# A change to a kernel

A Trainium2 kernel in raw Bass for eight cores. Each change is traced through the code before it is run; then its result is given, and at the end why.

## The inputs

From the reference program:

~~~python
kernel_name = 'mk_sandwich_d1_jaxref_r8_811da1'
~~~

The reference program's inputs, by name, type and shape, before any split over the cores:

~~~text
L0_attn_x: float32 [4, 1024, 128]
L0_attn_w_attn: float32 [384, 128]
L0_attn_b_attn: float32 [384]
L0_attn_w_proj: float32 [128, 128]
L0_attn_b_proj: float32 [128]
L0_attn_w_assign: float32 [64, 128]
L0_ffn_ln1_g: float32 [128]
L0_ffn_ln1_b: float32 [128]
L0_ffn_w_qkv: float32 [128, 384]
L0_ffn_b_qkv: float32 [384]
L0_ffn_w_o: float32 [128, 128]
L0_ffn_b_o: float32 [128]
L0_ffn_ln2_g: float32 [128]
L0_ffn_ln2_b: float32 [128]
L0_ffn_gate_w: float32 [128, 8]
L0_ffn_gate_b: float32 [8]
L0_ffn_W1: float32 [8, 128, 512]
L0_ffn_b1: float32 [8, 512]
L0_ffn_W2: float32 [8, 512, 128]
L0_ffn_b2: float32 [8, 128]
~~~

## The kernel

This version passes the check below. Parts that the changes do not touch are left out, as marked.

~~~python
import concourse.bass as bass
from concourse import mybir
from contextlib import ExitStack
P = 128
B, T, C = 4, 1024, 128
CORES = 8
OWN = B * T // CORES
H, D = 16, 8
HG, J = 4, 4
NT, NOWN = T // P, OWN // P
NCL, GS = 64, 32
NTPC = T // NCL
NCPG = GS // NTPC
NG = T // GS
E, DFF = 8, 512
FC = DFF // P
TK = T + NCL
PARTS = 3
PAIRS = [(1, 3), (1, 2), (1, 1), (2, 1), (3, 1), (2, 2)]
ROWS = len(PAIRS) * D
KROWS = ROWS + PARTS
MASK0 = 64
HW = 32
SCALE = float(D) ** -0.5
EPS = 1e-5
NEG = -1e30
fp32 = mybir.dt.float32
bf16 = mybir.dt.bfloat16
ALU = mybir.AluOpType
ACT = mybir.ActivationFunctionType
AX = mybir.AxisListType
def over(ap, n, axis=1):
    a = ap.unsqueeze(axis)
    s = list(a.shape)
    s[axis] = n
    return a.broadcast_to(s)
class Chain:
    def __init__(self, eng, sem):
        self.eng, self.sem, self.n = eng, sem, 0
# ... lines 40 to 45 left out
def program(nc, A, out):
    ctx = ExitStack()
    v = Buffers()
    with ctx:
        def sb(name, shape, dt=fp32):
            return ctx.enter_context(nc.sbuf_tensor(name, shape, dt))
        v.sem = lambda name: ctx.enter_context(nc.semaphore(name))
        dram = lambda name, shape: nc.dram_tensor(name, shape, bf16, kind="Internal").ap()
        v.q_dram = [dram(f"q_parts{s}", [H * D, len(PAIRS), n]) for s, n in ((1, T), (2, OWN))]
        v.k_dram = [dram(f"k_parts{s}", [H * D, len(PAIRS), n]) for s, n in ((1, TK), (2, T))]
        v.ps = ctx.enter_context(nc.psum_tensor("ps", [P, 8, 512], fp32))
        v.ident, v.identb = sb("ident", [P, P]), sb("identb", [P, P], bf16)
        v.X = sb("X", [P, NT, C])
        v.XN = sb("XN", [P, NT, C])
        v.Z = sb("Z", [P, NOWN, C])
        v.hT = sb("hT", [P, T])
        v.Qst = [sb(f"Qst{g}", [P, T // 512, J, 512], bf16) for g in range(HG)]
        v.Q2 = [q[:, 0, :, :].rearrange("p j n -> p (j n)").rearrange("p (h j n) -> p h j n", h=2, j=J) for q in v.Qst]
        v.Kst = [sb(f"Kst{g}", [P, J, TK], bf16) for g in range(HG)]
        v.Vst = sb("Vst", [P, NT, H, HW])
        v.Vcl = sb("Vcl", [P, H // 2, 2 * HW])
        work = sb("work", [P, 2 * (T + TK) + PARTS * (T + TK) // 2])
        place = [0]
# ... lines 69 to 75 left out
        v.ring = [carve(512) for _ in range(8)]
        v.Osb = [carve(512) for _ in range(2)]
        v.rec = carve(4 * J)
# ... lines 79 to 95 left out
        v.sm, v.wT, v.sm2 = sb("sm", [NT, P]), sb("wT", [NT, P]), sb("sm2", [NT, 2, E])
        v.Aw, v.cxT = sb("Aw", [P, NT, P]), sb("cxT", [P, P])
        v.Mneg, v.Mres = ([sb(f"{n}{i}", [P, J * 4]) for i in range(2)] for n in ("Mneg", "Mres"))
        v.Mpart = [sb(f"Mpart{i}", [P, PARTS * J * 4], bf16) for i in range(2)]
        v.MT = [sb(f"MT{i}", [PARTS * J * 4, P], bf16) for i in range(2)]
        v.was = sb("was", [P, NT, C])
        v.Y = v.was
        v.GL, v.red = sb("GL", [P, 6, NOWN, E]), sb("red", [P, 7, NOWN])
        v.EW = sb("EW", [P, NOWN, E])
        v.late = v.sem("late_loaded")
        v.experts_in = v.sem("experts_loaded")
        v.stacked = [[v.sem(f"stack{stage}_{g}_loaded") for g in range(HG)] for stage in (1, 2)]
        v.n_stacked = [0, 0]
        v.kc_stored = v.sem("clusters_parts_stored")
        v.stored = [v.sem(f"parts{stage}_stored") for stage in (1, 2)]
        prepare1(nc, A, v)
        attend(nc, 1, A, v)
        prepare2(nc, v)
        attend(nc, 2, A, v)
        route(nc, v)
        experts(nc, v, out)
def row_stats(dve, chain, v, src, n):
    for t in range(n):
        last = dve.bn_stats(v.stat[:, t, :], src(t))
    chain(last)
    for t in range(n):
        last = dve.bn_aggr(v.mv[:, t, :], v.stat[:, t, :])
# ... lines 123 to 125 left out
def prepare1(nc, A, v):
    S = {n: v.sem(f"p1_{n}") for n in (
# ... lines 128 to 137 left out
    v.n_stacked[0] = 16 * (3 + 2 + 1 + 1)
    Q, KL, KC = v.QF[:, :], v.KF[:, 0:T], v.KF[:, T:TK]
    with nc.Block() as block:
        @block.sync
        def _(sp):
            for n in range(2):
                sp.dma_start(v.X[:, n * 4:n * 4 + 4, :],
                             A["x"].rearrange("(t p) c -> p t c", p=P)[:, n * 4:n * 4 + 4, :]).then_inc(S[f"x{n}"], 16)
            for dst, src in early[0::2]:
                sp.dma_start(dst, src).then_inc(S["early"], 16)
            for g in range(2):
                constant_rows(sp, A, v, g)
            store_all(sp, qd, kd[:, :, 0:T], v, S, v.stored[0], T, T)
        @block.scalar
        def _(act):
            for dst, src in first:
                act.dma_start(dst, src).then_inc(S["first"], 16)
            for dst, src in early[1::2]:
                act.dma_start(dst, src).then_inc(S["early"], 16)
            act.wait_ge(S["aggr"], 1)
            act.activation(v.small[:, 0, :], v.mv[:, :, 1], ACT.Sqrt, bias=v.eps[:, 0:1]).then_inc(S["root"], 1)
            act.activation(v.small[:, 7, 0:1], v.eps[:, 0:1], ACT.Exp)
            act.wait_ge(S["turned"], 1)
            act.activation(v.hT[:, 0:512], v.ps[:, 0, :], ACT.Copy).then_inc(S["hT"], 1)
            act.wait_ge(S["turned"], 2)
            act.activation(v.hT[:, 512:T], v.ps[:, 1, :], ACT.Copy).then_inc(S["hT"], 1)
            act.wait_ge(S["shifted"], 1)
            act.activation(v.wT[:, :], v.sm[:, :], ACT.Exp).then_inc(S["ex"], 1)
            act.wait_ge(S["qf"], 1)
            act.activation(v.Qp[:, 0, :], Q, ACT.Copy).then_inc(S["q1"], 1)
            act.wait_ge(S["kf"], 1)
            act.activation(v.Kp[:, 0, 0:T], KL, ACT.Copy).then_inc(S["k1"], 1)
            act.wait_ge(S["qr"], 1)
            act.activation(v.Qp[:, 1, :], v.QR[:, :], ACT.Copy).then_inc(S["q2"], 1)
            act.wait_ge(S["kr"], 1)
            act.activation(v.Kp[:, 1, 0:T], v.KR[:, 0:T], ACT.Copy).then_inc(S["k2"], 1)
            act.wait_ge(S["cx_ps"], 1)
            act.activation(v.cxT[:, :], v.ps[:, 1, 0:P], ACT.Copy).then_inc(S["cx"], 1)
            for a in range(PARTS):
                act.wait_ge(S["kc1"], a + 1)
                store_part(act, kd[:, :, T:TK], 1, a, v.Kp[:, a, T:TK]).then_inc(v.kc_stored, 16)
        @block.gpsimd
        def _(pool):
            chain = Chain(pool, S["const"])
            chain(pool.memset(v.Vst[:, :, :, D:HW], 0.0))
            chain(pool.memset(v.Vcl[:, :, :], 0.0))
            chain(pool.memset(v.Vst[:, :, :, D:D + 1], 1.0))
            chain(pool.memset(v.Vcl[0:64, :, D:D + 1], 1.0))
            chain(pool.memset(v.Vcl[64:P, :, HW + D:HW + D + 1], 1.0))
            pool.wait_ge(S["q2"], 1)
            pool.tensor_tensor(v.Qp[:, 2, :], v.QR[:, :], v.Qp[:, 1, :], ALU.subtract).then_inc(S["q3"], 1)
# ... lines 189 to 294 left out
    at = [i for i, pair in enumerate(PAIRS) if pair[side] == a + 1]
    step = at[1] - at[0] if len(at) > 1 else 1
    return eng.dma_start(dram[:, at[0]:at[-1] + 1:step, :], over(src, len(at)))
def head_rows(dram, g):
    return dram[g * J * D:(g + 1) * J * D].rearrange("(j d) i n -> (d i) j n", j=J)
# ... lines 300 to 305 left out
def constant_rows(sp, A, v, g):
    qm, km = A["c_qrows"].bitcast(bf16), A["c_krows"].bitcast(bf16)
    for h in range(2):
        sp.dma_start(v.Qst[g][ROWS:P, h, :, :], over(qm[:, h * 512:h * 512 + 512], J)).then_inc(v.stacked[0][g], 16)
    sp.dma_start(v.Kst[g][ROWS:P, :, :], over(km, J)).then_inc(v.stacked[0][g], 16)
def late_loads(A, v):
    return [(v.bvrow[:, 1, :], A["b_v2"].partition_broadcast(P)), (v.w2[:, :], A["w_qkv2"]),
            (v.wp[:, :], A["w_proj"]), (v.wo[:, :], A["w_o"]),
            (v.bprow[:, :], A["b_proj"].partition_broadcast(P)), (v.borow[:, :], A["b_o"].partition_broadcast(P)),
            (v.gw[:, :], A["gate_w"]),
            (v.gbrow[:, :], A["gate_b"].partition_broadcast(P)), (v.iota[:, :], A["c_iota"]),
            (v.b1T[:, :, :], A["b1T"]), (v.b2b[:, :, :].rearrange("p e c -> p (e c)"), A["b2"].partition_broadcast(P))]
def expert_loads(A, v):
    return [(v.W1[:, :, :], A["W1"].rearrange("e p f -> p e f")),
            (v.W2[:, :, :, :].rearrange("p e f c -> p (e f) c"), A["W2"].rearrange("e (f p) c -> p (e f) c", p=P))]
def attend(nc, stage, A, v):
    S = {n: v.sem(f"a{stage}_{n}") for n in (
        "s1_full", "s1_free", "chain", "split", "turn", "mt", "rows0", "rows1", "s2_full", "exp", "av", "osb",
        "over", "normed")}
    full = stage == 2
    UNITS = 2 * HG
    QU = (OWN if full else T) // 2
    TILES = QU // P
    M = J * TILES
    PIECES = M if full else TILES
    CHUNKS = NT * J * QU // 512 if full else 2 + TILES
    START = PIECES + 3 if full else PIECES + 4
    LEAD = PIECES + 7 if full else 2 * PIECES + 2
    SPACED = (0, 1, 1, 2)
    TURN_AFTER, LAST_TURN_AFTER = (3, 3) if full else (2, 1)
    OVER_AFTER = 2 if full else 1
    LAG, GROUP = (8, 2) if full else (3, 1)
    RING = len(v.ring)
    SLOTS = 2
    place = lambda u: (u // 2, u % 2)
    queries = [v.Q2[g] if full else v.Qst[g] for g in range(HG)]
    def order():
        steps, waiting, due = [], [], []
        pieces = 0
        def look_ahead(want, c=0):
            nonlocal pieces
            while pieces < min(want, UNITS * PIECES):
                steps.append(("piece", pieces // PIECES, pieces % PIECES))
                pieces += 1
                if pieces == PIECES:
                    steps.append(("turn", 0, 0))
                elif pieces % PIECES == TURN_AFTER and pieces > 2 * PIECES:
                    steps.append(("turn", pieces // PIECES - 1, 0))
                if pieces == UNITS * PIECES:
                    due.append((c + LAST_TURN_AFTER, "turn", UNITS - 1, 0))
        def values(n):
            for w in waiting[:n]:
                steps.append(("av", *w))
                if w[1] == CHUNKS - 1:
                    steps.append(("copy", w[0], 0))
                    due.append((w[0] * CHUNKS + w[1] + LAG + OVER_AFTER, "over", w[0], 0))
            del waiting[:n]
        look_ahead(START)
        for c in range(UNITS * CHUNKS):
            steps.append(("chunk", c // CHUNKS, c % CHUNKS))
            waiting.append((c // CHUNKS, c % CHUNKS))
            look_ahead(LEAD + (c // 4 * 2 + SPACED[c % 4] if full else (c + 1) * PIECES // CHUNKS), c)
            if len(waiting) >= LAG:
                values(GROUP)
            for event in sorted(due):
                if event[0] <= c:
                    due.remove(event)
                    steps.append(event[1:])
        values(len(waiting))
        steps.extend(event[1:] for event in sorted(due))
        return steps
    STEPS = order()
    late, heavy = late_loads(A, v), expert_loads(A, v)
    v.n_late = 16 * len(late)
    with nc.Block() as block:
        @block.sync
        def _(sp):
            def load(g):
                for h in range(2):
                    half = head_rows(v.q_dram[stage - 1], g)[:, :, h * QU:h * QU + QU]
                    sp.dma_start(queries[g][0:ROWS, h, :, :], half).then_inc(v.stacked[stage - 1][g], 16)
                sp.dma_start(v.Kst[g][0:ROWS, :, 0:T], head_rows(v.k_dram[stage - 1][:, :, 0:T], g))\
                  .then_inc(v.stacked[stage - 1][g], 16)
                if not full:
                    sp.wait_ge(v.kc_stored, 16 * PARTS)
                    sp.dma_start(v.Kst[g][0:ROWS, :, T:TK], head_rows(v.k_dram[0][:, :, T:TK], g))\
                      .then_inc(v.stacked[0][g], 16)
            sp.wait_ge(v.stored[stage - 1], 16 * 2 * PARTS)
            for g in range(2):
                load(g)
            for u in range(UNITS):
                g, h = place(u)
                sp.wait_ge(S["mt"], u + 1)
                sp.dma_start(queries[g][ROWS:KROWS, h, :, :].rearrange("p j (t q) -> p (j t) q", q=P),
                             v.MT[u % SLOTS][0:PARTS * M, :]).then_inc(S[f"rows{u % SLOTS}"], 16)
                if u < HG - 2:
                    if not full:
                        constant_rows(sp, A, v, u + 2)
                    load(u + 2)
                if not full and u == SLOTS:
                    for dst, src in late:
                        sp.dma_start(dst, src).then_inc(v.late, 16)
                if full and u in (3, 5):
                    sp.dma_start(*heavy[u // 2 - 1]).then_inc(v.experts_in, 16)
            for s in range(SLOTS):
                sp.wait_ge(S[f"rows{s}"], 16 * (UNITS // SLOTS))
        def spare_bank(pe, turned, overs):
            for sem, n in (("mt", turned), ("normed", overs)):
                if n:
                    pe.wait_ge(S[sem], n)
        @block.tensor
        def _(pe):
            n1 = n2 = turned = overs = 0
            for kind, u, k in STEPS:
                g, h = place(u)
                Q, K = queries[g][:, h, :, :], v.Kst[g]
                if kind == "piece":
                    if k == 0:
                        pe.wait_ge(v.stacked[stage - 1][g], v.n_stacked[stage - 1])
                    if n1 >= 2:
                        pe.wait_ge(S["s1_free"], n1 - 1)
                    banks = v.ps[:, n1 % 2 * 2:n1 % 2 * 2 + 2, :]
                    if full:
                        t, j = k // J, k % J
                        for n in range(2):
                            last = pe.matmul(banks[:, n, :], Q[:, j, t * P:t * P + P],
                                             K[:, j, n * 512:n * 512 + 512], start=True, stop=True)
                    else:
                        q0, k0 = k * P, h * 512 + k * P
                        for j in range(J):
                            at = j % 2 * (P + NCL)
                            pe.matmul(banks[:, j // 2, at:at + P], Q[:, j, q0:q0 + P], K[:, j, k0:k0 + P],
                                      start=True, stop=True)
                            last = pe.matmul(banks[:, j // 2, at + P:at + P + NCL], Q[:, j, q0:q0 + P],
                                             K[:, j, T:TK], start=True, stop=True)
                    last.then_inc(S["s1_full"], 1)
                    n1 += 1
                elif kind == "turn":
                    pe.wait_ge(S["split"], u + 1)
                    spare_bank(pe, turned, overs)
                    pe.transpose(v.ps[0:PARTS * M, 7, 0:P // 2].bitcast(bf16), v.Mpart[u % SLOTS][:, 0:PARTS * M],
                                 v.identb[:, :])\
                      .then_inc(S["turn"], 1)
                    turned += 1
                elif kind == "chunk":
                    if k == 0:
                        pe.wait_ge(S[f"rows{u % SLOTS}"], 16 * (u // SLOTS + 1))
                    if n2 >= 2:
                        pe.wait_ge(S["exp"], n2 - 1)
                    o = v.ps[:, 4 + n2 % 2, :]
                    if full:
                        kt, j = k // 2, k % 2 * 2
                        for i in range(2):
                            last = pe.matmul(o[:, i * QU:i * QU + QU], K[:, j + i, kt * P:kt * P + P], Q[:, j + i, :],
                                             start=True, stop=True)
                    elif k < 2:
                        for i in range(2):
                            last = pe.matmul(o[64 * i:64 * i + 64, :], K[:, 2 * k + i, T:TK],
                                             Q[:, 2 * k + i, :], start=True, stop=True)
                    else:
                        q0, k0 = (k - 2) * P, h * 512 + (k - 2) * P
                        for j in range(J):
                            last = pe.matmul(o[:, j * P:j * P + P], K[:, j, k0:k0 + P], Q[:, j, q0:q0 + P],
                                             start=True, stop=True)
                    last.then_inc(S["s2_full"], 1)
                    n2 += 1
                elif kind == "av":
                    n = u * CHUNKS + k
                    pe.wait_ge(S["exp"], n + 1)
                    if k == 0 and u >= 1:
                        pe.wait_ge(S["osb"], u)
                    p = v.ring[n % RING]
                    if full:
                        kt = k // 2
                        for i in range(2):
                            j = k % 2 * 2 + i
                            last = pe.matmul(v.ps[HW * j:HW * j + HW, 6, 0:QU], v.Vst[:, kt, g * J + j, :],
                                             p[:, i * QU:i * QU + QU], start=kt == 0, stop=kt == NT - 1)
                    elif k < 2:
                        last = pe.matmul(v.ps[64 * k:64 * k + 64, 6, :], v.Vcl[:, g * 2 + k, :], p[:, :],
                                         start=True, stop=False, skip_group_check=True)
                    else:
# ... lines 488 to 501 left out
        def _(dve):
            chain = Chain(dve, S["chain"])
            n1 = 0
            for kind, u, k in STEPS:
                s = u % SLOTS
                if kind == "piece":
                    if k == 0 and u >= SLOTS:
                        dve.wait_ge(S["turn"], u - SLOTS + 1)
                    dve.wait_ge(S["s1_full"], n1 + 1)
                    banks = v.ps[:, n1 % 2 * 2:n1 % 2 * 2 + 2, :]
                    if full:
                        t, j = k // J, k % J
                        at = j * TILES + t
                        ins = dve.tensor_reduce(v.Mneg[s][:, at:at + 1], banks.rearrange("p a n -> p (a n)"),
                                                AX.X, ALU.max, negate=True)
                    else:
                        ins = dve.tensor_reduce(v.Mneg[s][:, :].rearrange("p (j t) -> p j t", j=J)[:, :, k],
                                                banks[:, :, 0:2 * (P + NCL)].rearrange("p a (j n) -> p a j n", j=2),
                                                AX.X, ALU.max, negate=True)
                    ins.then_inc(S["s1_free"], 1)
                    n1 += 1
                    if k == PIECES - 1:
                        m, r = v.Mneg[s][:, 0:M], v.Mres[s][:, 0:M]
                        part = [v.Mpart[s][:, a * M:a * M + M] for a in range(PARTS)]
                        dve.wait_ge(S["s1_free"], n1)
                        chain(dve.tensor_copy(part[0], m))
                        chain(dve.tensor_tensor(r, m, part[0], ALU.subtract))
                        chain(dve.tensor_copy(part[1], r))
                        dve.tensor_tensor(part[2], r, part[1], ALU.subtract).then_inc(S["split"], 1)
                elif kind == "turn":
                    if u >= SLOTS:
                        dve.wait_ge(S[f"rows{s}"], 16 * (u // SLOTS))
                    dve.wait_ge(S["turn"], u + 1)
                    dve.tensor_copy(v.MT[s][0:PARTS * M, :], v.ps[0:PARTS * M, 7, 0:P // 2].bitcast(bf16))\
                       .then_inc(S["mt"], 1)
                elif kind == "over":
                    g, h = place(u)
                    dve.wait_ge(S["over"], u + 1)
                    heads = v.ps[:, 7, 0:QU].rearrange("p (t j r) -> p t j r", t=TILES, j=J)
                    chain(dve.reciprocal(v.rec[:, 0:M], v.ps[:, 7, 0:QU].rearrange("p (n r) -> p n r", r=HW)[:, :, D]))
                    att = v.XN[:, h * TILES:h * TILES + TILES, g * J * D:(g + 1) * J * D]
                    dve.tensor_tensor(att.rearrange("p t (j d) -> p t j d", j=J), heads[:, :, :, 0:D],
                                      over(v.rec[:, 0:M].rearrange("p (t j) -> p t j", j=J), D, 3), ALU.mult)\
                       .then_inc(S["normed"], 1)
        @block.scalar
        def _(act):
            n = 0
            for kind, u, k in STEPS:
                if kind == "chunk":
                    act.wait_ge(S["s2_full"], n + 1)
                    if n >= RING:
                        act.wait_ge(S["av"], n - RING + 1)
                    act.activation(v.ring[n % RING][:, :], v.ps[:, 4 + n % 2, :], ACT.Exp, scale=SCALE)\
                       .then_inc(S["exp"], 1)
                    n += 1
                elif kind == "copy":
                    act.wait_ge(S["av"], (u + 1) * CHUNKS)
                    if u >= 2:
                        act.wait_ge(S["over"], u - 1)
                    act.activation(v.Osb[u % 2][:, 0:QU], v.ps[:, 6, 0:QU], ACT.Copy).then_inc(S["osb"], 1)
def project(pe, v, t, w):
    return pe.matmul(v.ps[:, t, 0:C], v.hT[:, t * P:t * P + P], w[:, :], start=True, stop=True)
def prepare2(nc, v):
    S = {n: v.sem(f"p2_{n}") for n in (
        "att_turned", "att0", "att1", "y_ps", "y", "z", "chain", "aggr", "root", "norm", "norm_s", "turned", "hT", "hTv",
        "q_ps", "k_ps", "v_ps", "qf", "kf", "q1", "k1",
        "qr", "kr", "q2", "k2", "q3", "k3", "const")}
    qd, kd = v.q_dram[1], v.k_dram[1]
    v.n_stacked[1] = 16 * 3
    Q, QR, K, KR = v.QF[:, 0:OWN], v.QR[:, 0:OWN], v.KF[:, 0:T], v.KR[:, 0:T]
    std, rstd, rz, vz, r2, rr, shift = (v.small[:, k, :] for k in range(7))
    col = lambda k: v.cols[:, k:k + 1]
    with nc.Block() as block:
        @block.tensor
        def _(pe):
            pe.wait_ge(v.late, v.n_late)
            for n in range(2):
                for t in range(n * 4, n * 4 + 4):
# ... lines 580 to 603 left out
        def _(act):
            act.wait_ge(S["att_turned"], 1)
            act.activation(v.hT[:, 0:512], v.ps[:, 6, :], ACT.Copy).then_inc(S["att0"], 1)
            for n, src in ((1, v.mv[:, :, 1]), (2, v.mv[:, :, 1]), (3, vz)):
                act.wait_ge(S["aggr"], n)
                act.activation(std, src, ACT.Sqrt, bias=v.eps[:, 0:1]).then_inc(S["root"], 1)
            act.wait_ge(S["aggr"], 4)
            for t in range(4, NT):
                act.activation(v.XN[:, t, :], v.X[:, t, :], ACT.Identity, bias=shift[:, t:t + 1], scale=rr[:, t:t + 1])\
                   .then_inc(S["norm_s"], 1)
            act.wait_ge(S["turned"], 1)
            act.activation(v.hT[:, 0:512], v.ps[:, 2, :], ACT.Identity, bias=col(v.B1), scale=col(v.G1))\
               .then_inc(S["hT"], 1)
            act.wait_ge(S["qf"], 1)
            act.activation(v.Qp[:, 0, 0:OWN], Q, ACT.Copy).then_inc(S["q1"], 1)
            act.wait_ge(S["kf"], 1)
            act.activation(v.Kp[:, 0, 0:T], K, ACT.Copy).then_inc(S["k1"], 1)
            act.wait_ge(S["qr"], 1)
            act.activation(v.Qp[:, 1, 0:OWN], QR, ACT.Copy).then_inc(S["q2"], 1)
            act.wait_ge(S["kr"], 1)
            act.activation(v.Kp[:, 1, 0:T], KR, ACT.Copy).then_inc(S["k2"], 1)
        @block.gpsimd
        def _(pool):
            chain = Chain(pool, S["const"])
            for g in range(HG):
                chain(pool.memset(v.Qst[g][:, 0, :, :].bitcast(fp32), 0.0))
            pool.wait_ge(S["q2"], 1)
            pool.tensor_tensor(v.Qp[:, 2, 0:OWN], QR, v.Qp[:, 1, 0:OWN], ALU.subtract).then_inc(S["q3"], 1)
            pool.wait_ge(S["z"], NOWN)
            pool.wait_ge(v.late, v.n_late)
            pool.tensor_tensor(v.Z[:, :, :], v.Z[:, :, :], over(v.borow[:, :], NOWN), ALU.add)
        @block.vector
# ... lines 636 to 693 left out
        def _(sp):
            store_all(sp, qd, kd, v, S, v.stored[1], OWN, T)
def route(nc, v):
    S = {n: v.sem(f"r_{n}") for n in (
# ... lines 698 to 702 left out
        def _(pe):
            for t in range(NOWN):
                last = pe.transpose(v.ps[:, 4, t * C:t * C + C], v.XN[:, t, :], v.ident[:, :])
            last.then_inc(S["att_turned"], 1)
            pe.wait_ge(S["att"], 1)
            for t in range(NOWN):
                project(pe, v, t, v.wo).then_inc(S["y_ps"], 1)
            for t in range(NOWN):
                pe.wait_ge(S["norm"], t + 1)
                last = pe.transpose(v.ps[:, 5, t * C:t * C + C], v.XN[:, t, :], v.ident[:, :])
            last.then_inc(S["turned"], 1)
        @block.scalar
        def _(act):
            act.wait_ge(S["att_turned"], 1)
            act.activation(v.hT[:, 0:OWN], v.ps[:, 4, :], ACT.Copy).then_inc(S["att"], 1)
            act.wait_ge(S["aggr"], 1)
            act.activation(std, v.mv[:, 0:NOWN, 1], ACT.Sqrt, bias=v.eps[:, 0:1]).then_inc(S["root"], 1)
            act.wait_ge(S["turned"], 1)
            act.activation(v.hT[:, 0:OWN], v.ps[:, 5, :], ACT.Identity, bias=col(v.B2), scale=col(v.G2))\
               .then_inc(S["hT"], 1)
        @block.vector
        def _(dve):
            chain = Chain(dve, S["chain"])
            for t in range(NOWN):
                dve.wait_ge(S["y_ps"], t + 1)
                dve.tensor_tensor(v.Z[:, t, :], v.Z[:, t, :], v.ps[:, t, 0:C], ALU.add).then_inc(S["added"], 1)
                if t >= 1:
                    dve.wait_ge(S["added"], t)
                    dve.bn_stats(v.stat[:, t - 1, :], v.Z[:, t - 1, :])
            dve.wait_ge(S["added"], NOWN)
            chain(dve.bn_stats(v.stat[:, NOWN - 1, :], v.Z[:, NOWN - 1, :]))
            for t in range(NOWN):
                last = dve.bn_aggr(v.mv[:, t, :], v.stat[:, t, :])
            last.then_inc(S["aggr"], 1)
            dve.wait_ge(S["root"], 1)
            chain(dve.reciprocal(rstd, std))
            for t in range(NOWN):
                dve.tensor_scalar(v.XN[:, t, :], v.Z[:, t, :], v.mv[:, t, 0:1], rstd[:, t:t + 1],
                                  ALU.subtract, ALU.mult).then_inc(S["norm"], 1)
def experts(nc, v, out):
    S = {n: v.sem(f"e_{n}") for n in (
# ... lines 744 to 781 left out
        def _(act):
            for e in range(E):
                if e == 1:
                    act.wait_ge(S["delta"], 1)
                    act.activation(v.red[:, 4, :], v.red[:, 3, :], ACT.Exp).then_inc(S["ex"], 1)
                if e >= 2:
                    act.wait_ge(S["out_ps"], e - 1)
                for f in range(FC):
                    act.wait_ge(S["hid_ps"], e * FC + f + 1)
                    act.activation(v.hid[e % 2 * FC + f][:, :], v.ps[:, f, :], ACT.Relu, bias=v.b1T[:, e, f:f + 1])\
                       .then_inc(S["relu"], 1)
            act.wait_ge(S["aggr"], 1)
            act.activation(std, v.mv[:, 0:NOWN, 1], ACT.Sqrt, bias=v.eps[:, 0:1]).then_inc(S["root"], 1)
# ... lines 795 to 856 left out
        def _(sp):
            sp.wait_ge(S["fin"], NOWN)
            sp.dma_start(out.rearrange("(t p) c -> p t c", p=P), v.Z[:, :, :]).then_inc(S["stored"], 16)
            sp.wait_ge(S["stored"], 16)
def constants(half):
# ... lines 862 to 864 left out
    def table(pos):
# ... lines 866 to 868 left out
        return np.ascontiguousarray(np.tile(a, (1, H)).T)
# ... lines 870 to 882 left out
    return {
# ... lines 884 to 888 left out
        "c_iota": np.tile(np.arange(E, dtype=f), (P, 1)),
# ... lines 890 to 892 left out
def kernel(**inputs):
# ... lines 894 to 910 left out
        b, half = core // 2, core % 2
# ... lines 912 to 917 left out
    A = {n[3:]: nc.dram_tensor(n, x.shape, mybir.dt.from_np(x.dtype), kind="ExternalInput").ap()
         for n, x in maps[0].items()}
    out = nc.dram_tensor("out_dram", (OWN, C), fp32, kind="ExternalOutput").ap()
# ... lines 921 to 924 left out
~~~

## The check

Each version is built for the chip and then run in the instruction-level simulator with its race detector on. The run must end, and the outputs must be finite and agree with the reference within bounds. A version can fail by a data race, a semaphore race, a deadlock, NaN or inf, wrong values, a read of memory that it has not written, or a refusal by the build. The simulator fills memory that was never written with NaN and refuses most reads of bytes that still belong to an earlier tile. The race detector takes semaphore waits and drains, with what follows from them, as order. Queue order serves between TensorE's matmuls and transposes, except in the row-tile case below; on another engine it does not order a compute instruction's write after an earlier compute instruction's read, whatever the distance. It also counts as data races, when nothing orders them, two engines on one PSUM bank and 32-partition quadrant, reads included; two matmuls from different row tiles of one tiling mode into one bank and quadrant; and two Pool instructions in which different Q7 cores both read or both write the same 16 partitions, the cores being counted from each operand's start partition. A wait on an engine's compute instruction covers its earlier compute instructions. Most reads of SBUF or PSUM bytes last written under another tensor's name are refused, padding included.

## Change 1, to the kernel above

~~~diff
--- before.py
+++ after.py
@@ -1,3 +1,4 @@
+import struct
 import concourse.bass as bass
 from concourse import mybir
 from contextlib import ExitStack
@@ -24,6 +25,7 @@
 SCALE = float(D) ** -0.5
 EPS = 1e-5
 NEG = -1e30
+TWO_ONES = struct.unpack("f", struct.pack("I", 0x3F803F80))[0]
 fp32 = mybir.dt.float32
 bf16 = mybir.dt.bfloat16
 ALU = mybir.AluOpType
@@ -60,8 +62,9 @@
         v.Z = sb("Z", [P, NOWN, C])
         v.hT = sb("hT", [P, T])
         v.Qst = [sb(f"Qst{g}", [P, T // 512, J, 512], bf16) for g in range(HG)]
-        v.Q2 = [q[:, 0, :, :].rearrange("p j n -> p (j n)").rearrange("p (h j n) -> p h j n", h=2, j=J) for q in v.Qst]
         v.Kst = [sb(f"Kst{g}", [P, J, TK], bf16) for g in range(HG)]
+        v.Q2 = [q[:, 0, 0:2, :].rearrange("p j n -> p (j n)") for q in v.Qst]
+        v.K2 = [k[:, :, :].rearrange("p j n -> p (j n)")[:, 0:2 * T].rearrange("p (j n) -> p j n", j=2) for k in v.Kst]
         v.Vst = sb("Vst", [P, NT, H, HW])
         v.Vcl = sb("Vcl", [P, H // 2, 2 * HW])
         work = sb("work", [P, 2 * (T + TK) + PARTS * (T + TK) // 2])
@@ -96,6 +99,7 @@
         v.sm, v.wT, v.sm2 = sb("sm", [NT, P]), sb("wT", [NT, P]), sb("sm2", [NT, 2, E])
         v.Aw, v.cxT = sb("Aw", [P, NT, P]), sb("cxT", [P, P])
         v.Mneg, v.Mres = ([sb(f"{n}{i}", [P, J * 4]) for i in range(2)] for n in ("Mneg", "Mres"))
+        v.Mhalf = [sb(f"Mhalf{i}", [P, 2, J * 4]) for i in range(2)]
         v.Mpart = [sb(f"Mpart{i}", [P, PARTS * J * 4], bf16) for i in range(2)]
         v.MT = [sb(f"MT{i}", [PARTS * J * 4, P], bf16) for i in range(2)]
         v.was = sb("was", [P, NT, C])
@@ -109,9 +113,9 @@
         v.kc_stored = v.sem("clusters_parts_stored")
         v.stored = [v.sem(f"parts{stage}_stored") for stage in (1, 2)]
         prepare1(nc, A, v)
-        attend(nc, 1, A, v)
+        attend1(nc, A, v)
         prepare2(nc, v)
-        attend(nc, 2, A, v)
+        attend2(nc, A, v)
         route(nc, v)
         experts(nc, v, out)
 def row_stats(dve, chain, v, src, n):
@@ -318,27 +322,23 @@
 def expert_loads(A, v):
     return [(v.W1[:, :, :], A["W1"].rearrange("e p f -> p e f")),
             (v.W2[:, :, :, :].rearrange("p e f c -> p (e f) c"), A["W2"].rearrange("e (f p) c -> p (e f) c", p=P))]
-def attend(nc, stage, A, v):
-    S = {n: v.sem(f"a{stage}_{n}") for n in (
+def attend1(nc, A, v):
+    S = {n: v.sem(f"a1_{n}") for n in (
         "s1_full", "s1_free", "chain", "split", "turn", "mt", "rows0", "rows1", "s2_full", "exp", "av", "osb",
         "over", "normed")}
-    full = stage == 2
     UNITS = 2 * HG
-    QU = (OWN if full else T) // 2
+    QU = T // 2
     TILES = QU // P
     M = J * TILES
-    PIECES = M if full else TILES
-    CHUNKS = NT * J * QU // 512 if full else 2 + TILES
-    START = PIECES + 3 if full else PIECES + 4
-    LEAD = PIECES + 7 if full else 2 * PIECES + 2
-    SPACED = (0, 1, 1, 2)
-    TURN_AFTER, LAST_TURN_AFTER = (3, 3) if full else (2, 1)
-    OVER_AFTER = 2 if full else 1
-    LAG, GROUP = (8, 2) if full else (3, 1)
+    PIECES = TILES
+    CHUNKS = 2 + TILES
+    START = PIECES + 4
+    TURN_AFTER, LAST_TURN_AFTER = 2, 1
+    OVER_AFTER = 1
+    LAG = 3
     RING = len(v.ring)
     SLOTS = 2
     place = lambda u: (u // 2, u % 2)
-    queries = [v.Q2[g] if full else v.Qst[g] for g in range(HG)]
     def order():
         steps, waiting, due = [], [], []
         pieces = 0
@@ -364,9 +364,9 @@
         for c in range(UNITS * CHUNKS):
             steps.append(("chunk", c // CHUNKS, c % CHUNKS))
             waiting.append((c // CHUNKS, c % CHUNKS))
-            look_ahead(LEAD + (c // 4 * 2 + SPACED[c % 4] if full else (c + 1) * PIECES // CHUNKS), c)
+            look_ahead(2 * PIECES + 2 + (c + 1) * PIECES // CHUNKS, c)
             if len(waiting) >= LAG:
-                values(GROUP)
+                values(1)
             for event in sorted(due):
                 if event[0] <= c:
                     due.remove(event)
@@ -375,38 +375,34 @@
         steps.extend(event[1:] for event in sorted(due))
         return steps
     STEPS = order()
-    late, heavy = late_loads(A, v), expert_loads(A, v)
+    late = late_loads(A, v)
     v.n_late = 16 * len(late)
     with nc.Block() as block:
         @block.sync
         def _(sp):
             def load(g):
                 for h in range(2):
-                    half = head_rows(v.q_dram[stage - 1], g)[:, :, h * QU:h * QU + QU]
-                    sp.dma_start(queries[g][0:ROWS, h, :, :], half).then_inc(v.stacked[stage - 1][g], 16)
-                sp.dma_start(v.Kst[g][0:ROWS, :, 0:T], head_rows(v.k_dram[stage - 1][:, :, 0:T], g))\
-                  .then_inc(v.stacked[stage - 1][g], 16)
-                if not full:
-                    sp.wait_ge(v.kc_stored, 16 * PARTS)
-                    sp.dma_start(v.Kst[g][0:ROWS, :, T:TK], head_rows(v.k_dram[0][:, :, T:TK], g))\
-                      .then_inc(v.stacked[0][g], 16)
-            sp.wait_ge(v.stored[stage - 1], 16 * 2 * PARTS)
+                    half = head_rows(v.q_dram[0], g)[:, :, h * QU:h * QU + QU]
+                    sp.dma_start(v.Qst[g][0:ROWS, h, :, :], half).then_inc(v.stacked[0][g], 16)
+                sp.dma_start(v.Kst[g][0:ROWS, :, 0:T], head_rows(v.k_dram[0][:, :, 0:T], g))\
+                  .then_inc(v.stacked[0][g], 16)
+                sp.wait_ge(v.kc_stored, 16 * PARTS)
+                sp.dma_start(v.Kst[g][0:ROWS, :, T:TK], head_rows(v.k_dram[0][:, :, T:TK], g))\
+                  .then_inc(v.stacked[0][g], 16)
+            sp.wait_ge(v.stored[0], 16 * 2 * PARTS)
             for g in range(2):
                 load(g)
             for u in range(UNITS):
                 g, h = place(u)
                 sp.wait_ge(S["mt"], u + 1)
-                sp.dma_start(queries[g][ROWS:KROWS, h, :, :].rearrange("p j (t q) -> p (j t) q", q=P),
+                sp.dma_start(v.Qst[g][ROWS:KROWS, h, :, :].rearrange("p j (t q) -> p (j t) q", q=P),
                              v.MT[u % SLOTS][0:PARTS * M, :]).then_inc(S[f"rows{u % SLOTS}"], 16)
                 if u < HG - 2:
-                    if not full:
-                        constant_rows(sp, A, v, u + 2)
+                    constant_rows(sp, A, v, u + 2)
                     load(u + 2)
-                if not full and u == SLOTS:
+                if u == SLOTS:
                     for dst, src in late:
                         sp.dma_start(dst, src).then_inc(v.late, 16)
-                if full and u in (3, 5):
-                    sp.dma_start(*heavy[u // 2 - 1]).then_inc(v.experts_in, 16)
             for s in range(SLOTS):
                 sp.wait_ge(S[f"rows{s}"], 16 * (UNITS // SLOTS))
         def spare_bank(pe, turned, overs):
@@ -418,26 +414,20 @@
             n1 = n2 = turned = overs = 0
             for kind, u, k in STEPS:
                 g, h = place(u)
-                Q, K = queries[g][:, h, :, :], v.Kst[g]
+                Q, K = v.Qst[g][:, h, :, :], v.Kst[g]
                 if kind == "piece":
                     if k == 0:
-                        pe.wait_ge(v.stacked[stage - 1][g], v.n_stacked[stage - 1])
+                        pe.wait_ge(v.stacked[0][g], v.n_stacked[0])
                     if n1 >= 2:
                         pe.wait_ge(S["s1_free"], n1 - 1)
                     banks = v.ps[:, n1 % 2 * 2:n1 % 2 * 2 + 2, :]
-                    if full:
-                        t, j = k // J, k % J
-                        for n in range(2):
-                            last = pe.matmul(banks[:, n, :], Q[:, j, t * P:t * P + P],
-                                             K[:, j, n * 512:n * 512 + 512], start=True, stop=True)
-                    else:
-                        q0, k0 = k * P, h * 512 + k * P
-                        for j in range(J):
-                            at = j % 2 * (P + NCL)
-                            pe.matmul(banks[:, j // 2, at:at + P], Q[:, j, q0:q0 + P], K[:, j, k0:k0 + P],
-                                      start=True, stop=True)
-                            last = pe.matmul(banks[:, j // 2, at + P:at + P + NCL], Q[:, j, q0:q0 + P],
-                                             K[:, j, T:TK], start=True, stop=True)
+                    q0, k0 = k * P, h * 512 + k * P
+                    for j in range(J):
+                        at = j % 2 * (P + NCL)
+                        pe.matmul(banks[:, j // 2, at:at + P], Q[:, j, q0:q0 + P], K[:, j, k0:k0 + P],
+                                  start=True, stop=True)
+                        last = pe.matmul(banks[:, j // 2, at + P:at + P + NCL], Q[:, j, q0:q0 + P],
+                                         K[:, j, T:TK], start=True, stop=True)
                     last.then_inc(S["s1_full"], 1)
                     n1 += 1
                 elif kind == "turn":
@@ -453,12 +443,7 @@
                     if n2 >= 2:
                         pe.wait_ge(S["exp"], n2 - 1)
                     o = v.ps[:, 4 + n2 % 2, :]
-                    if full:
-                        kt, j = k // 2, k % 2 * 2
-                        for i in range(2):
-                            last = pe.matmul(o[:, i * QU:i * QU + QU], K[:, j + i, kt * P:kt * P + P], Q[:, j + i, :],
-                                             start=True, stop=True)
-                    elif k < 2:
+                    if k < 2:
                         for i in range(2):
                             last = pe.matmul(o[64 * i:64 * i + 64, :], K[:, 2 * k + i, T:TK],
                                              Q[:, 2 * k + i, :], start=True, stop=True)
@@ -475,13 +460,7 @@
                     if k == 0 and u >= 1:
                         pe.wait_ge(S["osb"], u)
                     p = v.ring[n % RING]
-                    if full:
-                        kt = k // 2
-                        for i in range(2):
-                            j = k % 2 * 2 + i
-                            last = pe.matmul(v.ps[HW * j:HW * j + HW, 6, 0:QU], v.Vst[:, kt, g * J + j, :],
-                                             p[:, i * QU:i * QU + QU], start=kt == 0, stop=kt == NT - 1)
-                    elif k < 2:
+                    if k < 2:
                         last = pe.matmul(v.ps[64 * k:64 * k + 64, 6, :], v.Vcl[:, g * 2 + k, :], p[:, :],
                                          start=True, stop=False, skip_group_check=True)
                     else:
@@ -509,16 +488,9 @@
                         dve.wait_ge(S["turn"], u - SLOTS + 1)
                     dve.wait_ge(S["s1_full"], n1 + 1)
                     banks = v.ps[:, n1 % 2 * 2:n1 % 2 * 2 + 2, :]
-                    if full:
-                        t, j = k // J, k % J
-                        at = j * TILES + t
-                        ins = dve.tensor_reduce(v.Mneg[s][:, at:at + 1], banks.rearrange("p a n -> p (a n)"),
-                                                AX.X, ALU.max, negate=True)
-                    else:
-                        ins = dve.tensor_reduce(v.Mneg[s][:, :].rearrange("p (j t) -> p j t", j=J)[:, :, k],
-                                                banks[:, :, 0:2 * (P + NCL)].rearrange("p a (j n) -> p a j n", j=2),
-                                                AX.X, ALU.max, negate=True)
-                    ins.then_inc(S["s1_free"], 1)
+                    dve.tensor_reduce(v.Mneg[s][:, :].rearrange("p (j t) -> p j t", j=J)[:, :, k],
+                                      banks[:, :, 0:2 * (P + NCL)].rearrange("p a (j n) -> p a j n", j=2),
+                                      AX.X, ALU.max, negate=True).then_inc(S["s1_free"], 1)
                     n1 += 1
                     if k == PIECES - 1:
                         m, r = v.Mneg[s][:, 0:M], v.Mres[s][:, 0:M]
@@ -559,6 +531,236 @@
                     if u >= 2:
                         act.wait_ge(S["over"], u - 1)
                     act.activation(v.Osb[u % 2][:, 0:QU], v.ps[:, 6, 0:QU], ACT.Copy).then_inc(S["osb"], 1)
+def attend2(nc, A, v):
+    S = {n: v.sem(f"a2_{n}") for n in (
+        "slot_full", "slot_free", "chain", "chain_pool", "split", "rows0", "rows1", "s2_full", "exp", "av", "osb")}
+    spans = [(0, 0, 256), (0, 256, 256), (1, 0, 512), (2, 0, 512), (3, 0, 256), (3, 256, 256)]
+    UNITS = len(spans)
+    tiles = lambda u: spans[u][2] // P
+    keys = lambda u: 512 // spans[u][2]
+    stack = lambda u: v.Q2[spans[u][0]][:, 2 * spans[u][1]:2 * spans[u][1] + 2 * spans[u][2]].rearrange("p (j n) -> p j n", j=2)
+    loads_of = lambda g: 16 * 2 * (1 + sum(span[0] == g for span in spans))
+    steps_of = lambda u: NT // keys(u) * 2
+    pieces_of = lambda u: tiles(u) * 2 * 2
+    AHEAD, FIRST = 15, 11
+    TURN_AFTER, OVER_AFTER = 3, 1
+    LAG, GROUP = 2, 2
+    RING, BANKS = len(v.ring), 3
+    SLOTS = 2
+    def order():
+        steps, waiting, due = [], [], []
+        pieces = [(u, k) for u in range(UNITS) for k in range(pieces_of(u))]
+        fills = [(u, k) for u in range(UNITS) for k in range(steps_of(u))]
+        done = 0
+        def look_ahead(want, c):
+            nonlocal done
+            while done < min(want, len(pieces)):
+                u, k = pieces[done]
+                steps.append(("piece", u, k))
+                done += 1
+                if k == pieces_of(u) - 1:
+                    due.append((done + (0 if u == 0 else TURN_AFTER), "turn", u, 0))
+                for event in sorted(due):
+                    if event[0] <= done:
+                        due.remove(event)
+                        steps.append(event[1:])
+        look_ahead(FIRST, 0)
+        overs = []
+        for c, (u, k) in enumerate(fills):
+            steps.append(("fill", u, k))
+            waiting.append((u, k))
+            look_ahead(AHEAD + c, c)
+            if done == len(pieces) and due:
+                steps.extend(event[1:] for event in sorted(due))
+                due.clear()
+            if len(waiting) >= LAG + GROUP or c == len(fills) - 1:
+                while len(waiting) >= (LAG + GROUP if c < len(fills) - 1 else 1):
+                    for w in waiting[:GROUP]:
+                        assert w[0] == waiting[0][0]
+                    steps.append(("av", waiting[0][0], waiting[0][1] // GROUP))
+                    last = waiting[GROUP - 1]
+                    del waiting[:GROUP]
+                    if last[1] == steps_of(last[0]) - 1:
+                        steps.append(("copy", last[0], 0))
+                        overs.append((c + OVER_AFTER, last[0]))
+            for at, w in list(overs):
+                if at <= c:
+                    overs.remove((at, w))
+                    steps.append(("over", w, 0))
+        steps.extend(("over", w, 0) for at, w in overs)
+        return steps
+    STEPS = order()
+    slots = [(kind, u) for kind, u, k in STEPS if kind in ("piece", "turn", "over")]
+    turned, normed = ([slots.index((kind, u)) + 1 for u in range(UNITS)] for kind in ("turn", "over"))
+    heavy = expert_loads(A, v)
+    with nc.Block() as block:
+        @block.sync
+        def _(sp):
+            def load(g):
+                for i in range(2):
+                    rows = slice(64 * i, 64 * i + ROWS)
+                    for u in range(UNITS):
+                        if spans[u][0] == g:
+                            q0, nq = spans[u][1:]
+                            sp.dma_start(stack(u)[rows, :, :], head_rows(v.q_dram[1], g)[:, i::2, q0:q0 + nq])\
+                              .then_inc(v.stacked[1][g], 16)
+                    sp.dma_start(v.K2[g][rows, :, :], head_rows(v.k_dram[1], g)[:, i::2, :]).then_inc(v.stacked[1][g], 16)
+            sp.wait_ge(v.stored[1], 16 * 2 * PARTS)
+            for g in range(HG):
+                load(g)
+            sent = [0, 0]
+            for u in range(UNITS):
+                g, q0, nq = spans[u]
+                R = PARTS * 2 * tiles(u)
+                sp.wait_ge(S["slot_free"], turned[u])
+                for i in range(2):
+                    sp.dma_start(stack(u)[64 * i + ROWS:64 * i + KROWS, :, :].rearrange("p j (t q) -> p (j t) q", q=P),
+                                 v.MT[u % SLOTS][i * R:i * R + R, :]).then_inc(S[f"rows{u % SLOTS}"], 16)
+                sent[u % SLOTS] += 32
+                if u in (1, 2):
+                    sp.dma_start(*heavy[u - 1]).then_inc(v.experts_in, 16)
+            for s in range(SLOTS):
+                sp.wait_ge(S[f"rows{s}"], sent[s])
+        slot = lambda n: v.ps[:, n % 2 * 2:n % 2 * 2 + 2, :]
+        rows_in = lambda u: 32 * (u // SLOTS + 1)
+        @block.tensor
+        def _(pe):
+            n1 = n2 = groups = 0
+            def free_slot():
+                if n1 >= 2:
+                    pe.wait_ge(S["slot_free"], n1 - 1)
+                return slot(n1)
+            for kind, u, k in STEPS:
+                g, q0, nq = spans[u]
+                Q, K = stack(u), v.K2[g]
+                if kind == "piece":
+                    if k == 0:
+                        pe.wait_ge(v.stacked[1][g], loads_of(g))
+                    banks = free_slot()
+                    t, jp, half = k // 4, k // 2 % 2, k % 2
+                    for i in range(2):
+                        rows = slice(64 * i, 64 * i + KROWS)
+                        last = pe.matmul(banks[:, i, :], Q[rows, jp, t * P:t * P + P],
+                                         K[rows, jp, half * 512:half * 512 + 512], start=True, stop=True)
+                    last.then_inc(S["slot_full"], 1)
+                    n1 += 1
+                elif kind == "turn":
+                    R = PARTS * 4 * tiles(u)
+                    pe.wait_ge(S["split"], u + 1)
+                    banks = free_slot()
+                    ins = pe.transpose(banks[0:R, 0, 0:P // 2].bitcast(bf16), v.Mpart[u % SLOTS][:, 0:R], v.identb[:, :])
+                    ins.then_inc(S["slot_full"], 1)
+                    n1 += 1
+                elif kind == "fill":
+                    if k == 0:
+                        pe.wait_ge(S[f"rows{u % SLOTS}"], rows_in(u))
+                    if n2 >= 2:
+                        pe.wait_ge(S["exp"], n2 - 1)
+                    jp, kt = k % 2, k // 2 * keys(u)
+                    for a in range(keys(u)):
+                        for i in range(2):
+                            rows = slice(64 * i, 64 * i + KROWS)
+                            last = pe.matmul(v.ps[:, 4 + (n2 + i) % BANKS, a * nq:a * nq + nq],
+                                             K[rows, jp, (kt + a) * P:(kt + a) * P + P], Q[rows, jp, :],
+                                             start=True, stop=True)
+                    last.then_inc(S["s2_full"], 1)
+                    n2 += 2
+                elif kind == "av":
+                    groups += 1
+                    pe.wait_ge(S["exp"], 4 * groups)
+                    if k == 0 and u >= 1:
+                        pe.wait_ge(S["osb"], u)
+                    for a in range(keys(u)):
+                        kt = k * keys(u) + a
+                        for j in range(J):
+                            p = v.ring[(4 * (groups - 1) + j) % RING]
+                            last = pe.matmul(v.ps[HW * j:HW * j + HW, 7, 0:nq], v.Vst[:, kt, g * J + j, :],
+                                             p[:, a * nq:a * nq + nq], start=kt == 0, stop=kt == NT - 1)
+                    last.then_inc(S["av"], 1)
+                elif kind == "over":
+                    pe.wait_ge(S["osb"], u + 1)
+                    banks = free_slot()
+                    for t in range(tiles(u)):
+                        last = pe.transpose(banks[:, 0, t * P:t * P + P], v.Osb[u % 2][:, t * P:t * P + P], v.ident[:, :])
+                    last.then_inc(S["slot_full"], 1)
+                    n1 += 1
+        @block.vector
+        def _(dve):
+            chain = Chain(dve, S["chain"])
+            n1 = 0
+            for kind, u, k in STEPS:
+                s = u % SLOTS
+                g, q0, nq = spans[u]
+                if kind not in ("piece", "turn", "over"):
+                    continue
+                banks = slot(n1)
+                n1 += 1
+                if kind == "piece":
+                    t, jp, half = k // 4, k // 2 % 2, k % 2
+                    if k == 0 and u >= SLOTS:
+                        dve.wait_ge(S["split"], u - SLOTS + 1)
+                    dve.wait_ge(S["slot_full"], n1)
+                    highest = v.Mhalf[s][:, half, 0:4 * tiles(u)].rearrange("p (i j t) -> p i j t", i=2, j=2)[:, :, jp, t]
+                    dve.tensor_reduce(highest, banks, AX.X, ALU.max, negate=True).then_inc(S["slot_free"], 1)
+                elif kind == "turn":
+                    R = PARTS * 4 * tiles(u)
+                    if u >= SLOTS:
+                        dve.wait_ge(S[f"rows{s}"], rows_in(u - SLOTS))
+                    dve.wait_ge(S["slot_full"], n1)
+                    dve.tensor_copy(v.MT[s][0:R, :], banks[0:R, 0, 0:P // 2].bitcast(bf16)).then_inc(S["slot_free"], 1)
+                elif kind == "over":
+                    M = J * tiles(u)
+                    dve.wait_ge(S["slot_full"], n1)
+                    o = banks[:, 0, 0:nq]
+                    heads = o.rearrange("p (t j r) -> p t j r", t=tiles(u), j=J)
+                    chain(dve.reciprocal(v.rec[:, 0:M], o.rearrange("p (n r) -> p n r", r=HW)[:, :, D]))
+                    t0 = q0 // P
+                    att = v.XN[:, t0:t0 + tiles(u), g * J * D:(g + 1) * J * D]
+                    dve.tensor_tensor(att.rearrange("p t (j d) -> p t j d", j=J), heads[:, :, :, 0:D],
+                                      over(v.rec[:, 0:M].rearrange("p (t j) -> p t j", j=J), D, 3), ALU.mult)\
+                       .then_inc(S["slot_free"], 1)
+        @block.gpsimd
+        def _(pool):
+            chain = Chain(pool, S["chain_pool"])
+            n1 = 0
+            for kind, u, k in STEPS:
+                if kind not in ("piece", "turn", "over"):
+                    continue
+                n1 += 1
+                if kind == "piece" and k == pieces_of(u) - 1:
+                    s, M = u % SLOTS, 4 * tiles(u)
+                    m, r = v.Mneg[s][:, 0:M], v.Mres[s][:, 0:M]
+                    by_part = v.Mpart[s][:, 0:PARTS * M].rearrange("p (i a n) -> p i a n", i=2, a=PARTS)
+                    part = [by_part[:, :, a, :] for a in range(PARTS)]
+                    two = lambda ap: ap.rearrange("p (i n) -> p i n", i=2)
+                    pool.wait_ge(S["slot_free"], n1)
+                    if u >= SLOTS:
+                        pool.wait_ge(S["slot_free"], turned[u - SLOTS])
+                    chain(pool.tensor_tensor(m, v.Mhalf[s][:, 0, 0:M], v.Mhalf[s][:, 1, 0:M], ALU.min))
+                    chain(pool.tensor_copy(part[0], two(m)))
+                    chain(pool.tensor_tensor(two(r), two(m), part[0], ALU.subtract))
+                    chain(pool.tensor_copy(part[1], two(r)))
+                    pool.tensor_tensor(part[2], two(r), part[1], ALU.subtract).then_inc(S["split"], 1)
+        @block.scalar
+        def _(act):
+            n = groups = 0
+            for kind, u, k in STEPS:
+                if kind == "fill":
+                    act.wait_ge(S["s2_full"], n // 2 + 1)
+                    for i in range(2):
+                        if n >= RING:
+                            act.wait_ge(S["av"], (n - RING) // 4 + 1)
+                        act.activation(v.ring[n % RING][:, :], v.ps[:, 4 + n % BANKS, :], ACT.Exp, scale=SCALE)\
+                           .then_inc(S["exp"], 1)
+                        n += 1
+                elif kind == "av":
+                    groups += 1
+                elif kind == "copy":
+                    nq = spans[u][2]
+                    act.wait_ge(S["av"], groups)
+                    if u >= 2:
+                        act.wait_ge(S["slot_free"], normed[u - 2])
+                    act.activation(v.Osb[u % 2][:, 0:nq], v.ps[:, 7, 0:nq], ACT.Copy).then_inc(S["osb"], 1)
 def project(pe, v, t, w):
     return pe.matmul(v.ps[:, t, 0:C], v.hT[:, t * P:t * P + P], w[:, :], start=True, stop=True)
 def prepare2(nc, v):
@@ -567,7 +769,6 @@
         "q_ps", "k_ps", "v_ps", "qf", "kf", "q1", "k1",
         "qr", "kr", "q2", "k2", "q3", "k3", "const")}
     qd, kd = v.q_dram[1], v.k_dram[1]
-    v.n_stacked[1] = 16 * 3
     Q, QR, K, KR = v.QF[:, 0:OWN], v.QR[:, 0:OWN], v.KF[:, 0:T], v.KR[:, 0:T]
     std, rstd, rz, vz, r2, rr, shift = (v.small[:, k, :] for k in range(7))
     col = lambda k: v.cols[:, k:k + 1]
@@ -626,7 +827,8 @@
         def _(pool):
             chain = Chain(pool, S["const"])
             for g in range(HG):
-                chain(pool.memset(v.Qst[g][:, 0, :, :].bitcast(fp32), 0.0))
+                chain(pool.memset(v.Q2[g].bitcast(fp32), 0.0))
+                chain(pool.memset(v.K2[g][3 * HW:P, :, :].bitcast(fp32), TWO_ONES))
             pool.wait_ge(S["q2"], 1)
             pool.tensor_tensor(v.Qp[:, 2, 0:OWN], QR, v.Qp[:, 1, 0:OWN], ALU.subtract).then_inc(S["q3"], 1)
             pool.wait_ge(S["z"], NOWN)
~~~

### Trace

1. The diff in order.
 - `TWO_ONES` is the fp32 word 0x3F803F80, two bf16 ones.
 - `v.Q2` becomes a flat [128, 1024] view of each `Qst`. `v.K2` is a [128, 2, 1024] view of each `Kst`.
 - `v.Mhalf` adds two [128, 2, 16] fp32 tensors.
 - `attend` splits into `attend1` (the old non-full arms) and a new `attend2`.
 - `attend2` has six spans, slots in banks 0-3, scores in banks 4-6 and values in bank 7. Its semaphores are `slot_full`, `slot_free`, `chain`, `chain_pool`, `split`, `rows0/1`, `s2_full`, `exp`, `av` and `osb`. Pool takes over the splitting.
 - `prepare2` drops `n_stacked[1]`, and its Pool memsets now cover `Q2` and rows 96-127 of `K2`.

2. `attend1`. With full false the old constants were START = PIECES + 4, LEAD = 2 * PIECES + 2, LAG, GROUP = 3, 1, and turns 2 and 1. The new text writes the same values, and `queries[g]` was `v.Qst[g]`. `late` is still loaded at u == 2. Nothing changes in behaviour.

3. Operand bytes in `attend2`: who writes the rows the matmuls read? ROWS = 48 and KROWS = 51, so matmuls read rows 0-50 and 64-114.
 - `load` fills rows 0-47 and 64-111.
 - K rows 48-50 hold what `constant_rows` put into `Kst[ROWS:P]` in stage 1, under the same tensor name; the table's contents are left out.
 - K rows 112-114 come from `memset(v.K2[g][3 * HW:P ...], TWO_ONES)`, which starts at partition 96.
 - Q rows are zeroed by `memset(v.Q2[g].bitcast(fp32), 0.0)` and later receive the MT rows.
 
 1024 bf16 make 512 fp32 words, so the bitcast fits. All operands have a writer.

4. Load counts. Group 0 has two spans: for each i, two query DMAs and one key DMA, 6 in all, or 96. `loads_of(0)` = 16 * 2 * (1 + 2) = 96. Group 1 has 4 DMAs, 64, and `loads_of(1)` = 64. The counts agree.

5. PSUM banks. Do two row tiles meet in one bank? A piece writes row tile 0 to its slot's first bank and row tile 64 to the second. A fill writes item n to bank 4 + n % 3: n2 = 0 uses 4, 5; n2 = 2 uses 6, 4 after `exp >= 1`; n2 = 4 uses 5, 6 after `exp >= 3`. Bank 4 therefore changes row tile only after ACT has read item 0. In general items n2-3 and n2-2 are freed by `exp >= n2 - 1`. Slots are reused after `slot_free >= n1 - 1`, which covers item n1-2. No conflict arises here.

6. The Pool split. For unit 0 it waits `slot_free >= n1` with n1 counting all slot users so far, so both `Mhalf` halves are written. Taking the min of two negated maxima is right. From unit 2 it also waits for `turned[u - SLOTS]`, so the transpose of the old `Mpart` is finished. DVE overwrites `Mhalf[s]` only after `split >= u - 1`. Columns run (i, a, j, t); R = 6 * tiles rows per i match the [3, 2 * tiles, 128] destination. At four tiles MT uses 48 rows, its full height.

7. Step order and waits: does every turn come before the fill that needs it on PE's queue? The fill says `if k == 0: pe.wait_ge(S[f"rows{u % SLOTS}"], rows_in(u))`. The rows come from SP after `sp.wait_ge(S["slot_free"], turned[u])`, so DVE must have copied the result of PE's `turn` of that same unit.
 
 Counts, with NT = 8:
 - `pieces_of` = 4 * tiles = 8, 8, 16, 16, 8, 8; cumulative 8, 16, 32, 48, 56, 64.
 - `steps_of` = NT // keys * 2 = 8, 8, 16, 16, 8, 8; fills of unit u begin at c = 0, 8, 16, 32, 48, 56.
 
 A turn is due at `done + (0 if u == 0 else TURN_AFTER)`, hence at done = 8, 19, 35, 51, 59 for units 0-4. The last, due at 67, is flushed by `if done == len(pieces) and due`.

8. Running `order`.
 - `look_ahead(FIRST, 0)` makes 11 pieces and emits turn 0 at done = 8. Fill 0 comes after it.
 - After fill c, `look_ahead(AHEAD + c, c)` brings done to 15 + c. Before fill c = 8, done is 15 + 7 = 22; turn 1 was due at 19 and has been emitted. Unit 1 is in order.
 - Before fill c = 16, done is 15 + 15 = 30. Unit 2 needs 32 pieces and turn 2 needs done = 35, reached only after fill c = 20.
 
 So PE's program has `("fill", 2, 0)` ahead of the last two pieces of unit 2 and of `("turn", 2, 0)`.

9. Can anything else satisfy that wait? `rows_in(2)` = 32 * (2 // 2 + 1) = 64 on `rows0`. Unit 0 supplies 2 * 16 = 32. The other 32 are issued by SP for u = 2, after `slot_free >= turned[2]`. `slot_free` is incremented only by DVE, once per slot item, each after `slot_full >= n1` from PE. `turned[2]` counts turn 2 itself, which PE has not reached. The flush for finished pieces does not help, since done is 30 and not 64. The MATMULs stand behind PE's own wait, and PE runs its list in program order. The Trainium skill says matmuls start and complete in program order and that only LDWEIGHTS is pulled ahead, so the later turn cannot overtake. PE waits for SP, SP for DVE, and DVE for PE.

10. The remaining parts, briefly. Unit 3 has the same shape: before c = 32, done is 46, short of 51. ACT's ring wait at n = 8, `av >= 1`, is fed by the first av of unit 0, which is emitted after four fills; it needs `exp >= 4` only. `Osb` reuse waits for `normed[u - 2]`. In bank 7, av of unit u starts after `osb >= u`. None of these yields a fault met before the stop in step 9.

11. Weighing. The printed operands are supported by their writers, and no earlier unordered pair was found in the changed lines. The cycle at the first fill of unit 2 follows from constants alone and holds on every schedule. Left-out lines of `prepare2` and `store_all` could not alter the step list, which is printed whole. The forecast is a run that stops in `attend2` with PE on `rows0 >= 64`.

Verdict before the run: it deadlocks (chance of passing: 3 in 100).

### Result

The version was refused by the build.

~~~text
AssertionError: tensor_tensor on nc.gpsimd: min with in0 dt.float32, in1 dt.float32 and out dt.float32 has no Pool-engine datapath: with a floating-point out the Pool engine runs only pow, or add, subtract and mult on floating-point inputs (neuron-cc: NCC_IBIR766 "the Pool engine only supports pow/add/subtract/mult for float TensorTensor", or NCC_IXCG966 / NCC_IXCG083 when in0 is a 32- or 64-bit integer); use nc.vector.tensor_tensor
  line 1123, in kernel: program(nc, A, out)
  line 118, in program: attend2(nc, A, v)
  line 722, in attend2: @block.gpsimd
  line 739, in _: chain(pool.tensor_tensor(m, v.Mhalf[s][:, 0, 0:M], v.Mhalf[s][:, 1, 0:M], ALU.min))
~~~

## Trying a fix

The build refuses Pool's `tensor_tensor(m, ..., ALU.min)` at line 739: with float output Pool's `tensor_tensor` runs only pow, add, subtract and mult. Change 1 put there the merge of the two negated half maxima. DVE must do it after the last reduction's `slot_free`, and signal Pool; the split stays on Pool. No other printed Pool operation uses min. Step 8's cycle stands behind the refusal: turns 2 and 3 are due at 35 and 51 pieces, while 30 and 46 exist before fills 16 and 32, so `AHEAD` must be 20. Also, overs 3, 4 and 5 take adjacent slots. PE's `n1 - 1` leaves out the preceding over, so the next reciprocal may overwrite `v.rec` while the multiply reads it. A wait for `normed[u - 1]` orders them.

~~~diff
--- before.py
+++ after.py
@@ -534,5 +534,6 @@
 def attend2(nc, A, v):
     S = {n: v.sem(f"a2_{n}") for n in (
-        "slot_full", "slot_free", "chain", "chain_pool", "split", "rows0", "rows1", "s2_full", "exp", "av", "osb")}
+        "slot_full", "slot_free", "chain", "chain_pool", "merged", "split", "rows0", "rows1", "s2_full", "exp", "av",
+        "osb")}
     spans = [(0, 0, 256), (0, 256, 256), (1, 0, 512), (2, 0, 512), (3, 0, 256), (3, 256, 256)]
     UNITS = len(spans)
@@ -543,5 +544,5 @@
     steps_of = lambda u: NT // keys(u) * 2
     pieces_of = lambda u: tiles(u) * 2 * 2
-    AHEAD, FIRST = 15, 11
+    AHEAD, FIRST = 20, 11
     TURN_AFTER, OVER_AFTER = 3, 1
     LAG, GROUP = 2, 2
@@ -703,4 +704,9 @@
                     highest = v.Mhalf[s][:, half, 0:4 * tiles(u)].rearrange("p (i j t) -> p i j t", i=2, j=2)[:, :, jp, t]
                     dve.tensor_reduce(highest, banks, AX.X, ALU.max, negate=True).then_inc(S["slot_free"], 1)
+                    if k == pieces_of(u) - 1:
+                        M = 4 * tiles(u)
+                        dve.wait_ge(S["slot_free"], n1)
+                        dve.tensor_tensor(v.Mneg[s][:, 0:M], v.Mhalf[s][:, 0, 0:M], v.Mhalf[s][:, 1, 0:M], ALU.min)\
+                           .then_inc(S["merged"], 1)
                 elif kind == "turn":
                     R = PARTS * 4 * tiles(u)
@@ -711,4 +717,6 @@
                 elif kind == "over":
                     M = J * tiles(u)
+                    if u >= 1:
+                        dve.wait_ge(S["slot_free"], normed[u - 1])
                     dve.wait_ge(S["slot_full"], n1)
                     o = banks[:, 0, 0:nq]
@@ -723,9 +731,5 @@
         def _(pool):
             chain = Chain(pool, S["chain_pool"])
-            n1 = 0
             for kind, u, k in STEPS:
-                if kind not in ("piece", "turn", "over"):
-                    continue
-                n1 += 1
                 if kind == "piece" and k == pieces_of(u) - 1:
                     s, M = u % SLOTS, 4 * tiles(u)
@@ -734,8 +738,7 @@
                     part = [by_part[:, :, a, :] for a in range(PARTS)]
                     two = lambda ap: ap.rearrange("p (i n) -> p i n", i=2)
-                    pool.wait_ge(S["slot_free"], n1)
+                    pool.wait_ge(S["merged"], u + 1)
                     if u >= SLOTS:
                         pool.wait_ge(S["slot_free"], turned[u - SLOTS])
-                    chain(pool.tensor_tensor(m, v.Mhalf[s][:, 0, 0:M], v.Mhalf[s][:, 1, 0:M], ALU.min))
                     chain(pool.tensor_copy(part[0], two(m)))
                     chain(pool.tensor_tensor(two(r), two(m), part[0], ALU.subtract))
~~~

DVE runs the float min, and `merged` orders it before Pool's split. Reuse of `Mhalf` and `Mneg` two units later already waits for `split`. With `AHEAD` at 20, 35 and 51 pieces stand before fills 16 and 32, so each turn precedes its fill and every wait looks backward. One semaphore is added. The left-out layout of `work`, and the earlier weight loads, could still hide an overlap, which keeps some doubt. Chance of passing: 77 in 100.

The patched version passed the check.

The run confirms the three repairs together, not on a chip; the `AHEAD` and `normed[u - 1]` hunks were not tested alone. The patch cures the refusal, and gives up Pool's share of the merge. "`AHEAD` must be 20" is too strict: any value of 20 or more puts each turn before its fill, and 17 would do with `TURN_AFTER` at 0. The forecast guesses at the layout of `work`.

## Why change 1 failed

The operand types decide the case: `v.Mneg` and `v.Mhalf` come from `sb` without a dtype, so output and both inputs are `fp32`. The rule on Pool's operations comes from the message, and it is applied while the kernel is built, before anything can run. Before change 1, one Vector reduction took the maximum over both banks, so no min was needed.

On a chip. The build refuses this version, so no program exists and nothing reaches a chip.

The trace in hindsight. Step 6 missed the cause. Its arithmetic holds, since the min of two negated maxima is the negated maximum, but it did not ask whether Pool takes `ALU.min` on fp32. Step 11 then forecast a run that stops, where no run could start. The dtype and the `pool.` prefix were both printed.

The cycle of steps 7 to 9 recounts correctly, but no run shows it: a refusal comes ahead of any stall, which step 11's ranking ignored. The patched version raises `AHEAD` along with its other repairs, so its pass does not test the cycle alone.

Step 10 speaks only of faults met before the stop in step 9, which holds, but it does not look at `v.rec`, where a hazard lies after that stop. With `AHEAD` at 15, pieces end at c = 49 and the last turn is flushed there, so the overs of units 3, 4 and 5 take adjacent slots. For the over of unit 5, ACT's wait for `normed[3]` covers unit 3 but not unit 4. The race was not run; the patched version adds a wait that closes it.

To carry over. When a change moves elementwise work to Pool, check each instruction's operation against its operand dtypes before tracing waits: with a floating-point output, Pool's `tensor_tensor` runs only pow, or add, subtract and mult on floating-point inputs, and any other operation, such as `min`, is refused at build, ahead of any deadlock in the schedule.
